# A change to a kernel

A Trainium2 kernel in raw Bass. Each change is traced through the code before it is run; then its result is given, and at the end why.

## The inputs

From the reference program:

~~~python
kernel_name = 'mk_adaln_d1_jaxref_r4_3edea1'
~~~

The reference program's inputs, by name, type and shape:

~~~text
L0_attn_x: float32 [8, 1024, 256]
L0_attn_Wq: float32 [256, 256]
L0_attn_bq: float32 [256]
L0_attn_Wk: float32 [256, 256]
L0_attn_bk: float32 [256]
L0_attn_Wv: float32 [256, 256]
L0_attn_bv: float32 [256]
L0_attn_Wp: float32 [256, 256]
L0_attn_bp: float32 [256]
L0_ffn_wqkv: float32 [2, 256, 1536]
L0_ffn_q_scale: float32 [2, 64]
L0_ffn_k_scale: float32 [2, 64]
L0_ffn_wo: float32 [2, 512, 256]
L0_ffn_ln_g: float32 [2, 256]
L0_ffn_ln_b: float32 [2, 256]
L0_ffn_w1: float32 [2, 256, 1364]
L0_ffn_b1: float32 [2, 1364]
L0_ffn_w2: float32 [2, 682, 256]
L0_ffn_b2: float32 [2, 256]
L0_c: float32 [8, 256]
L0_wmod: float32 [256, 1536]
~~~

## The kernel

This version passes the check below. Parts that the changes do not touch are left out, as marked.

~~~python
from contextlib import ExitStack
import numpy as np
import concourse.bass as bass
from concourse import mybir
F32 = mybir.dt.float32
F32R = mybir.dt.float32r
BF16 = mybir.dt.bfloat16
I32 = mybir.dt.int32
ALU = mybir.AluOpType
ACT = mybir.ActivationFunctionType
AX = mybir.AxisListType
P = 128
B, T, C = 8, 1024, 256
TB = T // P
CK = C // P
# ... lines 16 to 49 left out
    def __init__(self, nc, ctx):
        self.nc, self.ctx, self.all, self.signals = nc, ctx, [], []
# ... lines 52 to 54 left out
def prime(nc, signals):
    with nc.Block() as block:
        @block.sync
        def _(sp):
            for s in signals[0::NENG]:
                sp.sem_inc(s.sem, s.at(0, 0))
        @block.gpsimd
        def _(pool):
            for s in signals[1::NENG]:
                pool.sem_inc(s.sem, s.at(0, 0))
        @block.scalar
        def _(act):
            for s in signals[2::NENG]:
                act.sem_inc(s.sem, s.at(0, 0))
        @block.tensor
        def _(pe):
            for s in signals[3::NENG]:
                pe.sem_inc(s.sem, s.at(0, 0))
        @block.vector
        def _(dve):
            for s in signals[4::NENG]:
                dve.sem_inc(s.sem, s.at(0, 0))
class Signal:
    def __init__(self, sems, nc, name, per, by=1):
        self.sem, self.per, self.by, self.seen = sems.enter_context(nc.semaphore(name)), per, by, 0
        sems.signals.append(self)
    def at(self, i, n):
        return i * (self.per * self.by) + ((self.per + n) * self.by + 1)
    def before(self, i, n):
        return self.at(i, n - self.per)
class Chain(Signal):
    def start(self, eng, i):
        self.eng, self.i, self.seen = eng, i, 0
# ... lines 88 to 99 left out
    chain.step(eng.scalar_tensor_tensor(out=tmp, in0=tmp, scalar=-0.5, in1=v, op0=ALU.mult, op1=ALU.mult))
    return eng.scalar_tensor_tensor(out=y, in0=tmp, scalar=1.5, in1=y, op0=ALU.add, op1=ALU.mult)
# ... lines 102 to 119 left out
        exp_done = sems.enter_context(nc.semaphore("m_exp_done"))
# ... lines 121 to 125 left out
        stored = sems.enter_context(nc.semaphore("m_stored"))
# ... lines 127 to 202 left out
MATRICES = (0, CK, 1, CK + 1)
# ... lines 204 to 223 left out
    closing = [x for g, n in later_groups for x in step_fills(g, n, 0, "closing")]
# ... lines 225 to 227 left out
ORDERS = fill_orders()
SLOT_OF = {what: n % NSLOT for n, (what, _) in enumerate(ORDERS["body"])}
# ... lines 230 to 232 left out
    for what, _ in sorted(ORDERS["body"], key=lambda x: groups_first(x[0]) if x[0][0] in "su" else (0, ())):
# ... lines 234 to 237 left out
COUNT_OF, FILLS_OF = fill_counts()
def fills_before():
    before = {}
    for mode, order in ORDERS.items():
        last = {} if mode == "lead" else {SLOT_OF[what]: (what, at - 1) for what, at in ORDERS["body"]}
        for what, at in order:
# ... lines 244 to 246 left out
FILL_BEFORE = fills_before()
# ... lines 248 to 251 left out
        sig = lambda name, per, by=1: Signal(sems, nc, name, per, by)
        plain = lambda name: sems.enter_context(nc.semaphore(name))
# ... lines 254 to 283 left out
        e_t = sb("a_e_t", [P, 2, 4, 512])
# ... lines 285 to 295 left out
        const_made = plain("a_const_made")
        hi_split = plain("a_w_hi_split")
        lo_split = plain("a_w_lo_split")
# ... lines 299 to 309 left out
        full = {key: sig(f"a_{key[0]}_full{key[1]}", n) for key, n in FILLS_OF.items()}
        read = {key: sig(f"a_{key[0]}_read{key[1]}", n) for key, n in FILLS_OF.items()}
# ... lines 312 to 330 left out
        gated = sig("a_gated", 4)
# ... lines 332 to 340 left out
        f_stored = sig("a_f_stored", 1, 16)
# ... lines 342 to 366 left out
        rows_of = lambda dram, i: dram[i].rearrange("(t p) c -> p t c", p=P)
# ... lines 368 to 646 left out
                def read_of(what, a):
                    _, _, back, k = slot_of(what)
                    pe.wait_ge(back.sem, back.at(a, k + 1))
# ... lines 650 to 740 left out
                def meet_values(g, n, a):
                    half, s = STEPS1[n]
                    lo = max(512 * half, P * s) - 512 * half
                    for pair in range(2):
                        read_of(("s", g, n, pair), a)
                    if g == 0 and s % 2 == 0 and s >= 4 * half:
                        read_of(("v", s // 2), a)
                    if s == 0:
                        pe.wait_ge(out_read.sem, out_read.at(a, 2 * g + half))
                    for h in range(4):
                        mm = pe.matmul(outp[32 * h:32 * h + VW, lo:512], v_t[:, s, 4 * g + h, :],
                                       e_t[:, (g * NSTEP + n) % 2, h, 0:512 - lo],
                                       start=(s == 0), stop=(s == 4 * half + 3))
                    mm.then_inc(values_met.sem, 1)
# ... lines 755 to 1009 left out
NWIN = T // WIN
PAIRS = H2 // 2
NPP = NWIN * PAIRS
INNER = H2 * D2
HID = C * 4 * 2 // 3
HK = -(-HID // P)
# ... lines 1016 to 1019 left out
UNIT = 2
UT = UNIT * WIN
NU = NWIN // UNIT
FIRST = -6
TURN_LAG = 3
MEET_LAG = TURN_LAG + 1
OUT_LAG = MEET_LAG + 1
E_RING = TURN_LAG + 1
# ... lines 1028 to 1031 left out
    return [(0, w), (1, w - 1)] if w % K_RING == 0 else [(0, w - 1), (1, w)]
# ... lines 1033 to 1040 stand in the diff
    freqs = np.arange(T, dtype=f)[:, None] * (f(1.0) / f(10000.0) ** (half / f(D2)))[None, :]
# ... lines 1042 to 1045 left out
    rows = np.stack([cos * scale, sin * scale, cos / scale, sin / scale]).astype(f)
# ... lines 1047 to 1071 stand in the diff
        if pp % PAIRS == PAIRS - 1 and 0 <= (pp + 1) // PAIRS < NWIN:
            slots["t"].append(("kT", (pp + 1) // PAIRS))
# ... lines 1074 to 1078 left out
        for piece, u, m in sorted(MLP_AT.get(pp, ()), key=lambda x: x[0] == "hT"):
# ... lines 1080 to 1084 left out
        if 0 <= pp - MEET_LAG < NPP and (pp - MEET_LAG) % PAIRS == 0:
            slots["ot"].append(("oT", (pp - MEET_LAG) // PAIRS))
        if 0 <= pp - OUT_LAG < NPP and (pp - OUT_LAG) % PAIRS == PAIRS - 1:
# ... lines 1088 to 1093 stand in the diff
                final):
    with ExitStack() as ctx:
        sb = lambda name, shape, dt=F32: ctx.enter_context(nc.sbuf_tensor(f"{pre}_{name}", shape, dt))
        ps = lambda name, shape, dt=F32: ctx.enter_context(nc.psum_tensor(f"{pre}_{name}", shape, dt))
        sig = lambda name, per, by=1: Signal(sems, nc, f"{pre}_{name}", per, by)
        plain = lambda name: sems.enter_context(nc.semaphore(f"{pre}_{name}"))
        part = lambda name, shape: [sb(f"{name}_{x}", shape, F32R) for x in ("hi", "lo")]
        wqkv_p = part("wqkv", [P, CK, 3 * INNER])
        wo_p = part("wo", [P, PAIRS, C])
# ... lines 1103 to 1113 left out
        fl = sb("fl", [P, TB, C])
        fr = sb("fr", [P, TB, C])
        x1_l = sb("x1_l", [P, UNIT, C]) if final else None
        hs = sb("hs", [P, TB, P])
# ... lines 1118 to 1132 left out
        total = sb("total", [P, NPP, 2])
        share = sb("share", [P, NPP, 2])
        e = sb("e", [P, E_RING, 2, 2 * WIN])
        e_t = sb("e_t", [P, 2, 4, WIN])
        o_p = part("o", [P, PAIRS, WIN])
# ... lines 1138 to 1144 left out
        h_t = part("h_t", [P, CK, UT])
# ... lines 1146 to 1150 left out
        full = {n: sig(f"full_{n}", sum(1 for f in fills if f[0] != "oT")) for n, fills in FILLS.items()}
        read = {n: sig(f"read_{n}", len(fills)) for n, fills in FILLS.items()}
        const_made = plain("const_made")
        stage_zero = plain("stage_zero")
        raw_loaded = [plain(f"raw_loaded{n}") for n in range(7)]
        hi_split = plain("hi_split")
        lo_split = plain("lo_split")
# ... lines 1158 to 1163 stand in the diff
        f_hi = sig("f_hi", 4)
# ... lines 1165 to 1172 left out
        rotated = sig("rotated", NWIN)
        exp_done = sig("exp_done", NPP)
        q_hi = sig("q_hi", NWIN)
        k_hi = sig("k_hi", NWIN)
        share_done = sig("share_done", NPP)
        e_done = sig("e_done", NPP)
        pairs_met = sig("pairs_met", NPP)
        o_hi = sig("o_hi", NWIN)
        shifted = sig("shifted", 2 * NWIN - 1, 16)
        normed = sig("normed", NU)
        h_ready = sig("h_ready", 2 * NU)
        h_hi = sig("h_hi", NU)
        h_lo = sig("h_lo", NU)
        gelu_done = sig("gelu_done", HK * NU)
        multiplied = sig("multiplied", 2 * NU)
        hid_hi = sig("hid_hi", 2 * NU)
        hid_lo = sig("hid_lo", 2 * NU)
        b2_added = sig("b2_added", NU)
        gated = sig("gated", NU)
        finished = sig("finished", NU)
        f_stored = [sig(f"f_stored{u}", 1, 16) for u in range(NU)]
# ... lines 1194 to 1197 left out
        def loop(eng, body):
            if turns == 1:
                body(0)
            else:
                with eng.Fori(0, turns) as i:
                    body(i)
# ... lines 1204 to 1209 stand in the diff
        w1_raw = [x[:, 0:2 * HPAD].rearrange("p (a n) -> p a n", a=2) for x in (fr_flat, ag_flat)]
# ... lines 1211 to 1214 left out
        pieces = [(wqkv_raw[n], wqkv_p[0][:, n, :], wqkv_p[1][:, n, :]) for n in range(CK)]
        pieces += [(w1_raw[n], w1_p[0][:, n, :, :], w1_p[1][:, n, :, :]) for n in range(CK)]
        pieces += [(w2_tail, w2_p[0][:, HK - 1, :], w2_p[1][:, HK - 1, :]),
                   (wo_raw, wo_p[0][:, :, :], wo_p[1][:, :, :]),
                   (w2_raw, w2_p[0][:, 0:HK - 1, :], w2_p[1][:, 0:HK - 1, :])]
        W1_PIECE, TAIL_PIECE = CK, 2 * CK
# ... lines 1221 to 1227 stand in the diff
                sp.dma_start(wqkv_raw[n], wqkv[n * P:(n + 1) * P, :]).then_inc(raw_loaded[n], 16)
            for u in range(NU // 2):
                sp.dma_start(fl[:, blocks_of(u), :], rows_of(f_in, 0, u)).then_inc(f_loaded[u // 2].sem, 16)
# ... lines 1231 to 1237 left out
            sp.dma_start(w2_tail[0:HLAST, :], w2[(HK - 1) * P:HID, :]).then_inc(raw_loaded[TAIL_PIECE], 16)
            sp.dma_start(wo_raw, wo.rearrange("(k p) c -> p k c", p=P)).then_inc(raw_loaded[TAIL_PIECE + 1], 16)
            sp.dma_start(w2_raw, w2[0:(HK - 1) * P, :].rearrange("(k p) c -> p k c", p=P))\
              .then_inc(raw_loaded[TAIL_PIECE + 2], 16)
# ... lines 1242 to 1249 stand in the diff
                for a in range(2):
                    sp.dma_start(b1_c[:, a, 0:HK - 1], b1[a * HID:a * HID + (HK - 1) * P]
                                 .rearrange("(m p) -> p m", p=P)).then_inc(small_loaded, 16)
                    sp.dma_start(b1_c[0:HLAST, a, HK - 1:HK], b1[a * HID + (HK - 1) * P:(a + 1) * HID]
                                 .rearrange("(p m) -> p m", m=1)).then_inc(small_loaded, 16)
# ... lines 1255 to 1297 stand in the diff
                pool.memset(raw[:, :, HID:HPAD], 0.0).then_inc(stage_zero, 1)
            pool.memset(fr[:, TB - UNIT:TB, :], 0.0).then_inc(stage_zero, 1)
            pool.memset(hs[:, :, :], 0.0).then_inc(stage_zero, 1)
# ... lines 1301 to 1308 left out
            pool.affine_select(out=ident[:, :], in_=ident[:, :], compare_op=ALU.not_equal, fill=1.0, base=0,
                               pattern=[[-1, P]], channel_multiplier=1).then_inc(const_made, 1)
            m = mask[:, :, :].rearrange("p a (b n) -> p (a b) n", b=2)
            pool.affine_select(out=m[:, 0:4:3, :], in_=m[:, 0:4:3, :], compare_op=ALU.is_ge, fill=MASKED,
                               base=0, pattern=[[0, 2], [1, WIN]], channel_multiplier=-1).then_inc(const_made, 1)
# ... lines 1314 to 1319 stand in the diff
# ... lines 1320 to 1327 left out
            def body(i, closing=False):
# ... lines 1329 to 1333 left out
                def scale_k(w):
                    pool.wait_ge(summed_parts.sem, summed_parts.at(i, 2 * w + 2))
                    pool.wait_ge(inv_done.sem, inv_done.at(i, w + 1))
# ... lines 1337 to 1345 stand in the diff
                def piece_of_mlp(piece, u, m):
# ... lines 1347 to 1354 left out
# ... lines 1355 to 1361 stand in the diff
                        name, n, _ = FILL_AT[(piece, u, m)]
# ... lines 1363 to 1375 stand in the diff
                        if 0 <= pp - 1 < NPP:
# ... lines 1377 to 1383 left out
        def _(act):
# ... lines 1385 to 1387 left out
            act.wait_ge(const_made, n_const - 1)
# ... lines 1389 to 1397 stand in the diff
                    if what == "v":
                        if w >= 3:
                            act.wait_ge(pairs_met.sem, pairs_met.at(i, PAIRS * (w - 1)))
# ... lines 1401 to 1423 left out
                def exponentials(pp):
# ... lines 1425 to 1431 left out
                    ins.then_inc(exp_done.sem, 1)
                def inverse_root(done, k, seeded, out, src, log):
# ... lines 1434 to 1444 stand in the diff
                    if piece == "moments":
                        inverse_root(var_done, u + 2, rstd_seeded, rstd[:, :], var[:, :], var_log[:, :])
                    elif piece == "hT":
                        act.wait_ge(h_ready.sem, h_ready.at(i, 2 * (u + 2)))
                        act.activation(h_t[0][:, :, :], h_scaled[:, :, :], ACT.Copy).then_inc(h_hi.sem, 1)
# ... lines 1450 to 1456 stand in the diff
                        if m == HK - 1:
                            act.preload_act_table_set("natural_log_exp_and_others")
# ... lines 1459 to 1467 stand in the diff
                            for c in range(CK):
                                src, _ = wait_full(("fT", half, c))
                                act.activation(turned[0][:, c, 1 + 512 * half:513 + 512 * half], src[:, :], ACT.Copy)\
                                    .then_inc(f_hi.sem, 1)
# ... lines 1472 to 1477 stand in the diff
# ... lines 1478 to 1499 left out
                    for x in pieces_at(pp, closing):
                        if x[0] != "moments":
# ... lines 1502 to 1512 stand in the diff
                eng.activation(dst, src, ACT.Copy).then_inc(read[name].sem, 1)
            loop(act, body)
        @block.tensor
        def _(pe):
            pe.wait_ge(const_made, n_const - 1)
            def body(i, closing=False):
                def fill(what):
# ... lines 1520 to 1528 stand in the diff
                    return mm
                def turn_f(half):
                    pe.wait_ge(f_loaded[half].sem, f_loaded[half].at(i, 2))
# ... lines 1532 to 1560 left out
                def scores(pp):
# ... lines 1562 to 1566 left out
                    for j, (a, b) in enumerate(((0, 0), (1, 0), (0, 1))):
                        for hh, (slot, done) in enumerate(to):
                            rows = slice(D2 * hh, D2 * (hh + 1))
                            mm = pe.matmul(slot[:, lo:2 * WIN], q_p[a][rows, w % 2, p, :],
                                           k_p[b][rows, p, key_slots(w), :],
# ... lines 1572 to 1579 stand in the diff
                            at = (2 * hh + b) * WIN
# ... lines 1581 to 1592 stand in the diff
                            mm = pe.matmul(bank["ot"][D2 * hh:D2 * (hh + 1), p * WIN:(p + 1) * WIN],
# ... lines 1594 to 1601 stand in the diff
                                   p == 0, p == PAIRS - 1)
                    mm.then_inc(done, 1)
                def piece_of_mlp(piece, u, m):
                    if piece == "hT":
                        pe.wait_ge(normed.sem, normed.at(i, u + 2))
                        slot, done = fill((piece, u, m))
                        for c in range(CK):
                            for t in range(UNIT):
                                at = c * UT + t * P
# ... lines 1611 to 1618 stand in the diff
# ... lines 1619 to 1622 left out
                    elif piece == "w2":
                        slot, done = fill((piece, u, m))
# ... lines 1625 to 1640 stand in the diff
# ... lines 1641 to 1651 left out
                        if pp % PAIRS == 3 and 0 <= (pp + 1) // PAIRS < NWIN:
# ... lines 1653 to 1658 stand in the diff
        @block.vector
        def _(dve):
            for n, (raw, hi, lo) in enumerate(pieces):
                dve.wait_ge(hi_split, n + 1)
                dve.tensor_tensor(lo, raw, hi.bitcast(F32), ALU.subtract).then_inc(lo_split, 1)
            dve.wait_ge(const_made, n_const - 1)
# ... lines 1665 to 1673 stand in the diff
# ... lines 1674 to 1701 left out
                        dve.wait_ge(full["et"].sem, full["et"].at(i, k + 1))
# ... lines 1703 to 1719 left out
                def key_lo(w):
                    src, back = wait_full(("kT", w))
                    dve.wait_ge(k_hi.sem, k_hi.at(i, w + 1))
# ... lines 1723 to 1730 stand in the diff
                    if pp >= 2:
                        dve.wait_ge(pairs_met.sem, pairs_met.at(i, pp - 1))
                    lo = 1 if pp < PAIRS else 0
                    dve.tensor_copy(e_t[:, pp % 2, :, :].rearrange("p (h b) t -> p h b t", h=2)[:, :, lo:, :],
                                    src[:, :].rearrange("p (h b t) -> p h b t", h=2, b=2)[:, :, lo:, :])\
                        .then_inc(back, 1)
                def split_f(half):
                    for c in range(CK):
                        dve.wait_ge(f_hi.sem, f_hi.at(i, CK * half + c + 1))
                        name, _, _ = FILL_AT[("fT", half, c)]
# ... lines 1741 to 1762 stand in the diff
# ... lines 1763 to 1777 left out
                def piece_of_mlp(piece, u, m):
# ... lines 1779 to 1782 left out
                    elif piece == "hT":
                        src, back = wait_full((piece, u, m))
# ... lines 1785 to 1788 left out
# ... lines 1789 to 1797 stand in the diff
                            name, n, _ = FILL_AT[(piece, u, m)]
                            dve.wait_ge(read[name].sem, read[name].at(i, n + 1))
                            dve.sem_inc(multiplied.sem, 1)
                    elif piece == "w2":
                        src, back = wait_full((piece, u, m))
# ... lines 1803 to 1809 left out
                def late_pieces(pp):
# ... lines 1811 to 1817 stand in the diff
                        if pp == FIRST:
# ... lines 1819 to 1824 stand in the diff
                            shares(pp - 1)
                        if pp == 0:
                            dve.memset(var_tmp[:, 0:1], 0.0)
                        if 0 <= pp < NPP:
# ... lines 1829 to 1836 stand in the diff
# ... lines 1837 to 1842 left out
                    if not closing:
# ... lines 1844 to 1849 left out
                        if 0 <= pp - OUT_LAG < NPP and (pp - OUT_LAG) % PAIRS == PAIRS - 1:
# ... lines 1851 to 1858 stand in the diff
_INS = (["L0_attn_x", "L0_c", "L0_wmod"] + ["L0_attn_W" + n for n in "qkvp"] + ["L0_attn_b" + n for n in "qkvp"]
        + ["L0_ffn_" + n for n in ("wqkv", "q_scale", "k_scale", "wo", "ln_g", "ln_b", "w1", "b1", "w2", "b2")])
DEPTH = 2
def stage(nc, program, *args):
    with ExitStack() as ctx:
        sems = Semaphores(nc, ctx)
        program(nc, sems, *args)
        clear(nc, sems.all)
def build(nc, ins, tables, out, turns=B):
# ... lines 1868 to 1879 left out
        final = layer == DEPTH - 1
# ... lines 1881 to 1897 left out
~~~

## The check

Each version is built for the chip and then run in the instruction-level simulator with its race detector on. The run must end, and the outputs must be finite and agree with the reference within bounds. A version can fail by a data race, a semaphore race, a deadlock, NaN or inf, wrong values, a read of memory that it has not written, or a refusal by the build. The simulator fills memory that was never written with NaN and refuses most reads of bytes that still belong to an earlier tile.

## Change 1, to the kernel above

~~~diff
--- before.py
+++ after.py
@@ -1033,8 +1033,10 @@
 def key_slots(w):
     slots = [u % K_RING for _, u in key_blocks(w)]
     return slice(slots[0], slots[-1] + 1, max(slots[-1] - slots[0], 1))
-STEPS = NPP + OUT_LAG
-F_LATER = FIRST + 3
+SPAN = NPP - FIRST
+F_LATER = 2
+def carried(pp):
+    return pp + SPAN if pp + SPAN < NPP + OUT_LAG else None
 def rotary_tables():
     f = np.float32
     half = np.arange(0, D2, 2, dtype=f)
@@ -1047,25 +1049,34 @@
     return np.ascontiguousarray(rows.reshape(4, NWIN, P, D2).transpose(0, 2, 1, 3)).reshape(4, T, D2)
 def plan_mlp():
     plan = {}
-    put = lambda step, *piece: plan.setdefault(step, []).append(piece)
-    for u, s in ((-1, FIRST), (0, 13), (1, 21), (2, 29)):
+    put = lambda step, piece, u, m: plan.setdefault(step if step < NPP else step - SPAN, [])\
+        .append((piece, u if step < NPP else u - NU, m))
+    for u, s in ((-1, 1), (0, 13), (1, 21), (2, 29)):
         put(s, "moments", u, None)
         put(s + 1, "norm", u, None)
         put(s + 2, "hT", u, None)
         for m in range(HK):
             put(s + 3, "ag", u, m)
         put(s + 4, "product", u, None)
-        put(s + 5 + int(u < 0), "w2", u, None)
-    assert max(plan) < STEPS and sum(len(x) for x in plan.values()) == NU * (5 + HK)
+        put(s + 5, "w2", u, None)
+    assert max(plan) < NPP and sum(len(x) for x in plan.values()) == NU * (5 + HK)
     return plan
 MLP_AT = plan_mlp()
 def plan_fills():
     slots = {name: [] for name in ("p", "t", "s0", "s1", "et", "ot", "m0", "m1")}
     n_m = 0
-    for pp in range(FIRST, STEPS):
+    for pp in range(FIRST, NPP):
         if pp in (FIRST, F_LATER):
-            slots["et"].append(("fT", int(pp == F_LATER), 0))
-            slots["ot"].append(("fT", int(pp == F_LATER), 1))
+            for c, name in enumerate(("et", "ot") if pp == F_LATER else ("s0", "s1")):
+                slots[name].append(("fT", int(pp == F_LATER), c))
+        late = carried(pp)
+        if late is not None:
+            if late - TURN_LAG < NPP:
+                slots["et"].append(("et", late - TURN_LAG))
+            if late - MEET_LAG < NPP and (late - MEET_LAG) % PAIRS == 0:
+                slots["ot"].append(("oT", (late - MEET_LAG) // PAIRS))
+            if (late - OUT_LAG) % PAIRS == PAIRS - 1:
+                slots["t"].append(("wo", (late - OUT_LAG) // PAIRS))
         for what, step in (("q", -6), ("k", -5), ("v", 0)):
             if (pp - step) % PAIRS == 0 and 0 <= (pp - step) // PAIRS < NWIN:
                 slots["p"].append((what, (pp - step) // PAIRS))
@@ -1088,6 +1099,7 @@
             slots["t"].append(("wo", (pp - OUT_LAG) // PAIRS))
     return slots
 FILLS = plan_fills()
+LATE_FILLS = {("et", pp) for pp in range(NPP - TURN_LAG, NPP)} | {("oT", NWIN - 1), ("wo", NWIN - 2), ("wo", NWIN - 1)}
 FILL_AT = {f: (name, n, sum(1 for x in fills[:n] if x[0] != "oT"))
            for name, fills in FILLS.items() for n, f in enumerate(fills)}
 def layer_stage(nc, sems, pre, f_in, f_out, tables, wqkv, qs, ks, wo, lg, lb, w1, b1, w2, b2, mod_dram, x1_dram, turns,
@@ -1158,6 +1170,7 @@
         small_loaded = plain("small_loaded")
         tab_loaded = plain("tab_loaded")
         tab_made = plain("tab_made")
+        stores_met = plain("stores_met")
         f_loaded = [sig(f"f_loaded{half}", 2, 16) for half in range(2)]
         gate_loaded = sig("gate_loaded", 1, 16)
         x1_loaded = sig("x1_loaded", NU, 16)
@@ -1204,6 +1217,10 @@
             body(turns, closing=True)
         def pieces_at(pp, closing):
             return [x for x in MLP_AT.get(pp, ()) if x[1] < 0 or not closing]
+        def item_at(signal, i, n, ago):
+            return signal.at(i, n - ago * signal.per)
+        def fill_at(signal, i, n, what, ago):
+            return item_at(signal, i, n + 1, ago - int(what in LATE_FILLS))
         sample_before = lambda i, closing: turns - 1 if closing or turns == 1 else (i + (turns - 1)) % turns
         blocks_of = lambda u: slice(UNIT * (u % NU), UNIT * (u % NU) + UNIT)
         rows_of = lambda dram, i, u: dram[i, UT * (u % NU):UT * (u % NU + 1), :].rearrange("(t p) c -> p t c", p=P)
@@ -1221,7 +1238,7 @@
         n_loads = [2 if W1_PIECE <= n < TAIL_PIECE else 1 for n in range(len(pieces))]
         NSMALL = 2 + 4 + 1
         NTAB = 4 + 2
-        n_const = 8 + int(final)
+        n_const = 14 + int(final)
         @block.sync
         def _(sp):
             for n in range(CK):
@@ -1242,8 +1259,10 @@
             for n in range(4):
                 sp.dma_start(tab[:, n // 2, n % 2, :, :], tables[n].rearrange("(p w) d -> p w d", p=P))\
                   .then_inc(tab_loaded, 16)
-            for u in range(NU // 2, NU):
+            for u in range(NU // 2, NU - 1):
                 sp.dma_start(fl[:, blocks_of(u), :], rows_of(f_in, 0, u)).then_inc(f_loaded[u // 2].sem, 16)
+            if final:
+                sp.dma_start(x1_l[:, :, :], rows_of(x1_dram, turns - 1, -2)).then_inc(x1_loaded.sem, 16)
             with nc.allow_non_contiguous_dma(reason="vectors that go one value to a partition"):
                 sp.dma_start(ln_g[:, :], lg.rearrange("(k p) -> p k", p=P)).then_inc(small_loaded, 16)
                 sp.dma_start(ln_b[:, :], lb.rearrange("(k p) -> p k", p=P)).then_inc(small_loaded, 16)
@@ -1255,43 +1274,48 @@
             sp.dma_start(b2_r[:, 0, :], b2.partition_broadcast(P)).then_inc(small_loaded, 16)
             def body(i, closing=False):
                 before = sample_before(i, closing)
-                if final:
-                    sp.wait_ge(finished.sem, finished.before(i, NU))
-                    sp.dma_start(x1_l[:, :, :], rows_of(x1_dram, before, -1)).then_inc(x1_loaded.sem, 16)
-                for pp in range(FIRST, STEPS):
-                    if not closing and 0 <= pp - OUT_LAG < NPP and (pp - OUT_LAG) % PAIRS == PAIRS - 1:
+                def shift(w, ago):
+                    _, n, _ = FILL_AT[("wo", w)]
+                    sp.wait_ge(read["t"].sem, fill_at(read["t"], i, n, ("wo", w), ago))
+                    sp.dma_start(hs[1:P, w, :], fr[0:P - 1, w, P:C]).then_inc(shifted.sem, 16)
+                    if w + 1 < NWIN:
+                        sp.dma_start(hs[0:1, w + 1, :], fr[P - 1:P, w, P:C]).then_inc(shifted.sem, 16)
+                def load_unit(u, sample):
+                    sp.dma_start(fl[:, blocks_of(u), :], rows_of(f_in, sample, u)).then_inc(f_loaded[u // 2].sem, 16)
+                for pp in range(FIRST, NPP):
+                    late = carried(pp)
+                    if late is not None and (late - OUT_LAG) % PAIRS == PAIRS - 1:
+                        shift((late - OUT_LAG) // PAIRS, 1)
+                        if late == NPP + OUT_LAG - 1 and not closing:
+                            load_unit(NU - 1, i)
+                    if not closing and 0 <= pp - OUT_LAG and (pp - OUT_LAG) % PAIRS == PAIRS - 1:
                         w = (pp - OUT_LAG) // PAIRS
-                        _, n, _ = FILL_AT[("wo", w)]
-                        sp.wait_ge(read["t"].sem, read["t"].at(i, n + 1))
-                        sp.dma_start(hs[1:P, w, :], fr[0:P - 1, w, P:C]).then_inc(shifted.sem, 16)
-                        if w + 1 < NWIN:
-                            sp.dma_start(hs[0:1, w + 1, :], fr[P - 1:P, w, P:C]).then_inc(shifted.sem, 16)
+                        shift(w, 0)
                         if w % UNIT == UNIT - 1:
-                            u = w // UNIT
-                            nxt = 0 if turns == 1 else (i + 1) % turns
-                            sp.dma_start(fl[:, blocks_of(u), :], rows_of(f_in, nxt, u))\
-                              .then_inc(f_loaded[u // 2].sem, 16)
+                            load_unit(w // UNIT, 0 if turns == 1 else (i + 1) % turns)
                     for piece, u, m in pieces_at(pp, closing):
                         if piece != "w2":
                             continue
                         name, n, _ = FILL_AT[(piece, u, m)]
                         if final:
-                            sp.wait_ge(finished.sem, finished.at(i, u + 2))
+                            sp.wait_ge(finished.sem, finished.at(i, u + 3))
                         else:
                             sp.wait_ge(read[name].sem, read[name].at(i, n + 1))
+                            sp.sem_inc(stores_met, 1)
                         sp.dma_start(rows_of(f_out, before if u < 0 else i, u), fr[:, blocks_of(u), :])\
                           .then_inc(f_stored[u % NU].sem, 16)
-                        if final and not closing:
+                        if final and u == -2:
+                            sp.dma_start(x1_l[:, :, :], rows_of(x1_dram, before, -1)).then_inc(x1_loaded.sem, 16)
+                        elif final and not closing:
                             if u == -1:
                                 sp.dma_start(gate_r[:, 0, :], mod_dram[i, NMOD - 1, :].partition_broadcast(P))\
                                   .then_inc(gate_loaded.sem, 16)
-                            if u + 1 < NU - 1:
-                                sp.dma_start(x1_l[:, :, :], rows_of(x1_dram, i, u + 1)).then_inc(x1_loaded.sem, 16)
+                            sp.dma_start(x1_l[:, :, :], rows_of(x1_dram, i, u + 1)).then_inc(x1_loaded.sem, 16)
             loop(sp, body)
             for u in range(NU):
-                sp.wait_ge(f_stored[u].sem, f_stored[u].at(turns, int(u == NU - 1)))
+                sp.wait_ge(f_stored[u].sem, f_stored[u].at(turns, int(u >= NU - 2)))
             for half in range(2):
-                sp.wait_ge(f_loaded[half].sem, f_loaded[half].at(turns, 2))
+                sp.wait_ge(f_loaded[half].sem, f_loaded[half].at(turns, 2 - half))
         @block.gpsimd
         def _(pool):
             for raw in w1_raw:
@@ -1314,6 +1338,12 @@
             pool.affine_select(out=m[:, 1:3, :], in_=m[:, 1:3, :], compare_op=ALU.is_ge,
                                fill=MASKED, base=0, pattern=[[0, 2], [-1, WIN]], channel_multiplier=1)\
                 .then_inc(const_made, 1)
+            pool.memset(e[:, E_RING - 1, :, :], 0.0).then_inc(const_made, 1)
+            pool.memset(total[:, :, :], 1.0).then_inc(const_made, 1)
+            pool.memset(e_t[:, :, :, :], 0.0).then_inc(const_made, 1)
+            pool.memset(fl[:, TB - UNIT:TB, :], 0.0).then_inc(const_made, 1)
+            for x in h_t:
+                pool.memset(x[:, :, :].bitcast(F32), 0.0).then_inc(const_made, 1)
             pool.wait_ge(tab_loaded, 16 * NTAB)
             for a in range(2):
                 scales = qk_scale[:, a, :].rearrange("p (r d) -> p r d", r=2)
@@ -1337,9 +1367,9 @@
                     pool.tensor_tensor(qk_rot[:, 1, :, :], qk_rot[:, 1, :, :],
                                        inv[:, w, H2:2 * H2].unsqueeze(2).broadcast_to([P, H2, D2]), ALU.mult)\
                         .then_inc(rotated.sem, 1)
-                def share_out(pp):
+                def share_out(pp, ago=0):
                     lo = WIN if pp < PAIRS else 0
-                    pool.wait_ge(share_done.sem, share_done.at(i, pp + 1))
+                    pool.wait_ge(share_done.sem, item_at(share_done, i, pp + 1, ago))
                     weights = e[:, pp % E_RING, :, lo:]
                     pool.tensor_tensor(weights, weights, share[:, pp, :].unsqueeze(2)
                                        .broadcast_to([P, 2, 2 * WIN - lo]), ALU.mult).then_inc(e_done.sem, 1)
@@ -1355,7 +1385,7 @@
                     elif piece == "product":
                         for half in range(2):
                             ms = slice(HK // 2 * half, HK // 2 * (half + 1))
-                            pool.wait_ge(hid_hi.sem, hid_hi.at(i, 2 * (u + 1) + half + 1))
+                            pool.wait_ge(hid_hi.sem, hid_hi.at(i, 2 * (u + 2) + half + 1))
                             pool.tensor_tensor(hid_p[1][:, ms, :], ag[:, ms, 0, :], hid_p[0][:, ms, :].bitcast(F32),
                                                ALU.subtract).then_inc(hid_lo.sem, 1)
                     elif piece == "w2" and final:
@@ -1363,13 +1393,15 @@
                         pool.wait_ge(read[name].sem, read[name].at(i, n + 1))
                         if u >= 0:
                             pool.wait_ge(gate_loaded.sem, gate_loaded.at(i, 1))
-                        pool.wait_ge(x1_loaded.sem, x1_loaded.at(i, u + 2))
+                        pool.wait_ge(x1_loaded.sem, x1_loaded.at(i, u + 3))
                         rows = fr[:, blocks_of(u), :]
                         pool.tensor_tensor(rows, rows, gate_r[:, :, :].broadcast_to([P, UNIT, C]), ALU.mult)\
                             .then_inc(gated.sem, 1)
-                        pool.wait_ge(gated.sem, gated.at(i, u + 2))
+                        pool.wait_ge(gated.sem, gated.at(i, u + 3))
                         pool.tensor_tensor(rows, rows, x1_l[:, :, :], ALU.add).then_inc(finished.sem, 1)
-                for pp in range(FIRST, STEPS):
+                for pp in range(FIRST, NPP):
+                    if carried(pp) == NPP:
+                        share_out(NPP - 1, ago=1)
                     if not closing:
                         if pp % PAIRS == 1 and (pp + 3) // PAIRS < NWIN:
                             rotate((pp + 3) // PAIRS)
@@ -1389,9 +1421,9 @@
             act.preload_act_table_set("natural_log_exp_and_others")
             def body(i, closing=False):
                 act_steps.start(act, i)
-                def wait_full(what):
+                def wait_full(what, ago=0):
                     name, n, k = FILL_AT[what]
-                    act.wait_ge(full[name].sem, full[name].at(i, k + 1))
+                    act.wait_ge(full[name].sem, fill_at(full[name], i, k, what, ago))
                     return bank[name], read[name].sem
                 def take_projected(what, w):
                     src, back = wait_full((what, w))
@@ -1434,11 +1466,10 @@
                     act.wait_ge(done.sem, done.at(i, k))
                     act_steps.step(act.activation(log, src, ACT.Ln))
                     act.activation(out, log, ACT.Exp, scale=-0.5).then_inc(seeded.sem, 1)
-                def values_hi(w):
-                    act.wait_ge(pairs_met.sem, pairs_met.at(i, PAIRS * (w + 1)))
+                def values_hi(w, ago=0):
+                    act.wait_ge(pairs_met.sem, item_at(pairs_met, i, PAIRS * (w + 1), ago))
                     if w:
-                        _, _, k = FILL_AT[("wo", w - 1)]
-                        act.wait_ge(full["t"].sem, full["t"].at(i, k + 1))
+                        wait_full(("wo", w - 1), ago)
                     act.activation(o_p[0][:, :, :].rearrange("p a t -> p (a t)"), bank["ot"][:, :], ACT.Copy)\
                         .then_inc(o_hi.sem, 1)
                 def piece_of_mlp(piece, u, m):
@@ -1450,7 +1481,7 @@
                     elif piece == "ag":
                         if m == 0:
                             act.preload_act_table(ACT.Gelu)
-                            act.wait_ge(multiplied.sem, multiplied.at(i, 2 * (u + 1)))
+                            act.wait_ge(multiplied.sem, multiplied.at(i, 2 * (u + 2)))
                         src, _ = wait_full((piece, u, m))
                         act.activation(ag[:, m, 1, :], src[:, UT:2 * UT], ACT.Gelu, bias=b1_c[:, 1, m:m + 1])\
                             .then_inc(gelu_done.sem, 1)
@@ -1459,9 +1490,10 @@
                     elif piece == "product":
                         for half in range(2):
                             ms = slice(HK // 2 * half, HK // 2 * (half + 1))
-                            act.wait_ge(multiplied.sem, multiplied.at(i, 2 * (u + 1) + half + 1))
+                            act.wait_ge(multiplied.sem, multiplied.at(i, 2 * (u + 2) + half + 1))
                             act.activation(hid_p[0][:, ms, :], ag[:, ms, 0, :], ACT.Copy).then_inc(hid_hi.sem, 1)
-                for pp in range(FIRST, STEPS):
+                for pp in range(FIRST, NPP):
+                    late = carried(pp)
                     if not closing:
                         if pp in (FIRST, F_LATER):
                             half = int(pp == F_LATER)
@@ -1472,6 +1504,12 @@
                         if pp == FIRST:
                             act.wait_ge(lo_split, len(pieces))
                             act.wait_ge(small_loaded, 16 * NSMALL)
+                    if late is not None:
+                        if late - TURN_LAG < NPP:
+                            take_turned(act, i, late - TURN_LAG, ago=1)
+                        if (late - MEET_LAG) % PAIRS == PAIRS - 1:
+                            values_hi((late - MEET_LAG) // PAIRS, ago=1)
+                    if not closing:
                         if pp % PAIRS == 2 and (pp + 6) // PAIRS < NWIN:
                             take_projected("q", (pp + 6) // PAIRS)
                         if pp % PAIRS == 3 and (pp + 5) // PAIRS < NWIN:
@@ -1502,11 +1540,11 @@
                             piece_of_mlp(*x)
                 if not closing:
                     act_steps.end()
-            def take_turned(eng, i, pp):
+            def take_turned(eng, i, pp, ago=0):
                 name, n, k = FILL_AT[("et", pp)]
-                eng.wait_ge(full[name].sem, full[name].at(i, k + 1))
+                eng.wait_ge(full[name].sem, fill_at(full[name], i, k, ("et", pp), ago))
                 if pp >= 2:
-                    eng.wait_ge(pairs_met.sem, pairs_met.at(i, pp - 1))
+                    eng.wait_ge(pairs_met.sem, item_at(pairs_met, i, pp - 1, ago))
                 lo = 1 if pp < PAIRS else 0
                 dst = e_t[:, pp % 2, :, :].rearrange("p (h b) t -> p h b t", h=2)[:, :, lo:, :]
                 src = bank[name][:, :].rearrange("p (h b t) -> p h b t", h=2, b=2)[:, :, lo:, :]
@@ -1520,9 +1558,9 @@
                     name, n, _ = FILL_AT[what]
                     pe.wait_ge(read[name].sem, read[name].at(i, n))
                     return bank[name], full[name].sem
-                def read_of(what):
+                def read_of(what, ago=0):
                     name, n, _ = FILL_AT[what]
-                    pe.wait_ge(read[name].sem, read[name].at(i, n + 1))
+                    pe.wait_ge(read[name].sem, fill_at(read[name], i, n, what, ago))
                 def three(out, lhs, rhs, first, last):
                     for j, (a, b) in enumerate(((0, 0), (0, 1), (1, 0))):
                         mm = pe.matmul(out, lhs(a), rhs(b), start=(first and j == 0), stop=(last and j == 2))
@@ -1572,8 +1610,8 @@
                                            start=(j == 0), stop=(j == 2))
                             if j == 2:
                                 mm.then_inc(done, 1)
-                def turn_weights(pp):
-                    pe.wait_ge(e_done.sem, e_done.at(i, pp + 1))
+                def turn_weights(pp, ago=0):
+                    pe.wait_ge(e_done.sem, item_at(e_done, i, pp + 1, ago))
                     slot, done = fill(("et", pp))
                     for hh in range(2):
                         for b in range(1 if pp < PAIRS else 0, 2):
@@ -1581,12 +1619,12 @@
                             mm = pe.transpose(slot[:, at:at + WIN], e[:, pp % E_RING, hh, b * WIN:(b + 1) * WIN],
                                               ident[:, :])
                     mm.then_inc(done, 1)
-                def meet_values(pp):
+                def meet_values(pp, ago=0):
                     w, p = pp // PAIRS, pp % PAIRS
-                    read_of(("et", pp))
+                    read_of(("et", pp), ago)
                     if p == 0:
                         slot, _ = fill(("oT", w))
-                        read_of(("v", w))
+                        read_of(("v", w), ago)
                     first = 1 if w == 0 else 0
                     for hh in range(2):
                         for b, u in key_blocks(w):
@@ -1594,8 +1632,8 @@
                                            v[:, u % 3, 2 * p + hh, :], e_t[:, pp % 2, 2 * hh + b, :],
                                            start=(b == first), stop=(b == 1))
                     mm.then_inc(pairs_met.sem, 1)
-                def project_out(w):
-                    read_of(("oT", w))
+                def project_out(w, ago=0):
+                    read_of(("oT", w), ago)
                     slot, done = fill(("wo", w))
                     for p in range(PAIRS):
                         mm = three(slot[:, 0:C], lambda a: o_p[a][:, p, :], lambda b: wo_p[b][:, p, :],
@@ -1611,8 +1649,6 @@
                                 mm = pe.transpose(slot[:, at:at + P], hn[:, t, c * P:(c + 1) * P], ident[:, :])
                         mm.then_inc(done, 1)
                     elif piece == "ag":
-                        if u < 0 and m == 0:
-                            pe.wait_ge(lo_split, len(pieces))
                         pe.wait_ge(h_lo.sem, h_lo.at(i, u + 2))
                         slot, done = fill((piece, u, m))
                         for a in range(2):
@@ -1625,16 +1661,25 @@
                         for t in range(UNIT):
                             for m in range(HK):
                                 if t == 0 and m % (HK // 2) == 0:
-                                    pe.wait_ge(hid_lo.sem, hid_lo.at(i, 2 * (u + 1) + m // (HK // 2) + 1))
+                                    pe.wait_ge(hid_lo.sem, hid_lo.at(i, 2 * (u + 2) + m // (HK // 2) + 1))
                                 mm = three(slot[:, t * C:(t + 1) * C], lambda a: hid_p[a][:, m, t * P:(t + 1) * P],
                                            lambda b: w2_p[b][:, m, :], m == 0, m == HK - 1)
                         mm.then_inc(done, 1)
-                for pp in range(FIRST, STEPS):
+                for pp in range(FIRST, NPP):
+                    late = carried(pp)
                     if not closing:
                         if pp in (FIRST, F_LATER):
                             turn_f(int(pp == F_LATER))
                         if pp == FIRST:
                             pe.wait_ge(lo_split, CK)
+                    if late is not None:
+                        if late - TURN_LAG < NPP:
+                            turn_weights(late - TURN_LAG, ago=1)
+                        if late - MEET_LAG < NPP:
+                            meet_values(late - MEET_LAG, ago=1)
+                        if late == NPP + OUT_LAG - 1:
+                            project_out(NWIN - 1, ago=1)
+                    if not closing:
                         if pp % PAIRS == 2 and (pp + 6) // PAIRS < NWIN:
                             project("q", (pp + 6) // PAIRS)
                         if pp % PAIRS == 3 and (pp + 5) // PAIRS < NWIN:
@@ -1653,6 +1698,9 @@
                             turn_qk("kT", (pp + 1) // PAIRS)
                         if 0 <= pp - OUT_LAG < NPP and (pp - OUT_LAG) % PAIRS == PAIRS - 1:
                             project_out((pp - OUT_LAG) // PAIRS)
+                    if late == NPP:
+                        pe.wait_ge(lo_split, len(pieces))
+                        project_out(NWIN - 2, ago=1)
                     for x in sorted(pieces_at(pp, closing), key=lambda x: x[0] == "hT"):
                         piece_of_mlp(*x)
             loop(pe, body)
@@ -1665,9 +1713,9 @@
             def body(i, closing=False):
                 dve_steps.start(dve, i)
                 step = dve_steps.step
-                def wait_full(what):
+                def wait_full(what, ago=0):
                     name, n, k = FILL_AT[what]
-                    dve.wait_ge(full[name].sem, full[name].at(i, k + 1))
+                    dve.wait_ge(full[name].sem, fill_at(full[name], i, k, what, ago))
                     return bank[name], read[name].sem
                 def sum_squares(w):
                     dve.wait_ge(squared.sem, squared.at(i, w + 1))
@@ -1723,8 +1771,8 @@
                     hi, lo = (x[:, :, w % K_RING, :] for x in k_p)
                     dve.tensor_tensor(lo, src[:, :].rearrange("p (a t) -> p a t", a=PAIRS), hi.bitcast(F32),
                                       ALU.subtract).then_inc(back, 1)
-                def shares(pp):
-                    dve.wait_ge(exp_done.sem, exp_done.at(i, pp + 1))
+                def shares(pp, ago=0):
+                    dve.wait_ge(exp_done.sem, item_at(exp_done, i, pp + 1, ago))
                     dve.reciprocal(share[:, pp, :], total[:, pp, :]).then_inc(share_done.sem, 1)
                 def take_turned(pp):
                     src, back = wait_full(("et", pp))
@@ -1741,22 +1789,22 @@
                         cols = slice(1 + 512 * half, 513 + 512 * half)
                         dve.tensor_tensor(turned[1][:, c, cols], bank[name][:, :], turned[0][:, c, cols].bitcast(F32),
                                           ALU.subtract).then_inc(read[name].sem, 1)
-                def values_lo(w):
-                    dve.wait_ge(o_hi.sem, o_hi.at(i, w + 1))
+                def values_lo(w, ago=0):
+                    dve.wait_ge(o_hi.sem, item_at(o_hi, i, w + 1, ago))
                     dve.tensor_tensor(o_p[1][:, :, :].rearrange("p a t -> p (a t)"), bank["ot"][:, :],
                                       o_p[0][:, :, :].rearrange("p a t -> p (a t)").bitcast(F32), ALU.subtract)\
                         .then_inc(read["ot"].sem, 1)
-                def add_attention(w):
-                    src, back = wait_full(("wo", w))
+                def add_attention(w, ago=0):
+                    src, back = wait_full(("wo", w), ago)
                     stored = f_stored[w // UNIT]
-                    dve.wait_ge(stored.sem, stored.at(i, 1) if w // UNIT == NU - 1 else stored.at(i, 0))
+                    dve.wait_ge(stored.sem, stored.at(i, int(w // UNIT == NU - 2)))
                     dve.tensor_tensor(fr[:, w, :], src[:, 0:C], fl[:, w, :], ALU.add).then_inc(back, 1)
                 def moments(u):
                     w = UNIT * (u % NU)
-                    _, n, _ = FILL_AT[("wo", w + UNIT - 1)]
-                    count = lambda signal, n: signal.before(i, n) if u < 0 else signal.at(i, n)
-                    dve.wait_ge(read["t"].sem, count(read["t"], n + 1))
-                    dve.wait_ge(shifted.sem, count(shifted, min(2 * (w + UNIT), 2 * NWIN - 1)))
+                    last = ("wo", w + UNIT - 1)
+                    _, n, _ = FILL_AT[last]
+                    dve.wait_ge(read["t"].sem, fill_at(read["t"], i, n, last, int(u < 0)))
+                    dve.wait_ge(shifted.sem, item_at(shifted, i, min(2 * (w + UNIT), 2 * NWIN - 1), int(u < 0)))
                     for t in range(UNIT):
                         dve.bn_stats(stats[:, t, 0, :], fr[:, w + t, 0:P])
                         ins = dve.bn_stats(stats[:, t, 1, :], hs[:, w + t, :])
@@ -1789,9 +1837,9 @@
                         dve.sem_inc(back, 1)
                     elif piece == "ag":
                         if m == 0:
-                            dve.wait_ge(hid_lo.sem, hid_lo.at(i, 2 * (u + 1)))
+                            dve.wait_ge(hid_lo.sem, hid_lo.at(i, 2 * (u + 2)))
                         src, back = wait_full((piece, u, m))
-                        dve.wait_ge(gelu_done.sem, gelu_done.at(i, HK * (u + 1) + m + 1))
+                        dve.wait_ge(gelu_done.sem, gelu_done.at(i, HK * (u + 2) + m + 1))
                         dve.scalar_tensor_tensor(out=ag[:, m, 0, :], in0=src[:, 0:UT], scalar=b1_c[:, 0, m:m + 1],
                                                  in1=ag[:, m, 1, :], op0=ALU.add, op1=ALU.mult).then_inc(back, 1)
                         if m % (HK // 2) == HK // 2 - 1:
@@ -1811,7 +1859,10 @@
                     for x in pieces_at(pp, closing):
                         if x[0] in ("w2", "moments", "norm", "hT"):
                             piece_of_mlp(*x)
-                for pp in range(FIRST, STEPS):
+                for pp in range(FIRST, NPP):
+                    late = carried(pp)
+                    if late == NPP:
+                        shares(NPP - 1, ago=1)
                     if not closing:
                         if pp in (FIRST, F_LATER):
                             split_f(int(pp == F_LATER))
@@ -1819,6 +1870,12 @@
                             dve.wait_ge(const_made, n_const)
                             dve.wait_ge(tab_made, 4)
                             dve.wait_ge(small_loaded, 16 * NSMALL)
+                    if late is not None:
+                        if (late - MEET_LAG) % PAIRS == PAIRS - 1:
+                            values_lo((late - MEET_LAG) // PAIRS, ago=1)
+                        if (late - OUT_LAG) % PAIRS == PAIRS - 1:
+                            add_attention((late - OUT_LAG) // PAIRS, ago=1)
+                    if not closing:
                         if 0 <= pp < NPP:
                             scores_met(pp)
                         if 0 <= pp - 1 < NPP:
@@ -1829,8 +1886,6 @@
                             row_tops(pp)
                         if pp % PAIRS == 2 and 0 <= (pp + 2) // PAIRS < NWIN:
                             query_lo((pp + 2) // PAIRS)
-                    if pp < 0:
-                        late_pieces(pp)
                     if closing:
                         activated(pp, 0, 3)
                     else:
@@ -1851,8 +1906,7 @@
                             add_attention((pp - OUT_LAG) // PAIRS)
                         if pp % PAIRS == 1 and (pp + 3) // PAIRS < NWIN:
                             inverse_norms((pp + 3) // PAIRS)
-                    if pp >= 0:
-                        late_pieces(pp)
+                    late_pieces(pp)
                 if not closing:
                     dve_steps.end()
             loop(dve, body)
~~~

### Trace

1. The diff, hunk by hunk.
- Constants: `STEPS` goes; `SPAN = NPP - FIRST`, `F_LATER = 2`, `carried` arrive.
- `plan_mlp`: unit -1 starts at step 1; steps from NPP on wrap with `u - NU`.
- `plan_fills`: first fT fills move to s0/s1; late et, oT, wo fills lead the et, ot, t lists. `LATE_FILLS`, `item_at`, `fill_at` follow.
- `stores_met` is new; `n_const` goes from 8 to 14 (plus `final`).
- SP: fl blocks 6 and 7 are no longer preloaded; x1_l is preloaded; shifts, stores and end waits are re-indexed.
- Pool: six `const_made` memsets (e slot 3, total, e_t, fl tail, both h_t); `share_out` gets `ago`.
- ACT, PE, DVE: late blocks with `ago=1`; counts go from `u + 1` to `u + 2`; the PE's `lo_split` wait moves.

2. Step numbers. NWIN = 8, NU = 4, HK = 6 and, from `pp % PAIRS == 3` and the window arithmetic, PAIRS = 4, NPP = 32. SPAN is 38 and OUT_LAG is 5. `carried` gives -6→32, -5→33, -4→34, -3→35, -2→36, then None. So et 29, 30, 31 are turned at -6, -5, -4; values meet for 28 to 31 at -6 to -3; wo 6 runs at -6 and wo 7 at -2. `LATE_FILLS` names just et 29–31, oT 7, wo 6 and wo 7. The lists agree.

3. Do the shifted counts line up? `at(i, n)` is `i*per + per + n + 1`, and prime supplies `at(0, 0)`. For wo 6, `fill_at(..., ago=1)` subtracts `1 - 1 = 0` turns, so it is this turn's first t fill. For oT 6, not late, it subtracts one turn: n = 8 of per 9, so `at(0, 9 - 9)`, which prime meets. The waits close in turn 0 and in the closing turn, as the late blocks are outside `if not closing`.

4. MLP order. Unit 2: moments 29, norm 30, hT 31; then ag 32→-6, product 33→-5, w2 34→-4, with u = -2. Ag order in a turn is -2, -1, 0, 1, so `2 * (u + 2)` and `HK * (u + 2)` start at 0. hT order is -1, 0, 1, 2, so `h_ready.at(i, 2 * (u + 2))` gives 2, 4, 6, 8. For ag of -2, `h_lo.at(i, u + 2)` is `at(i, 0)`: the previous turn's hT. Counts agree.

5. fl and the stores. `load_unit(NU - 1, i)` follows `shift(7, 1)`, which waits for the read of wo 7, after both late `add_attention` calls. Half 1 then sees unit 2 preloaded and unit 3 loaded in turn; `turn_f(1)` is at step 2, after -2. At the end half 1 is short by one, which `at(turns, 2 - half)` states. `f_stored`: unit 2 (blocks 4, 5) is stored at -4 and rewritten by wo 4 later, so `int(w // UNIT == NU - 2)` is needed; unit 3 is stored at step 6, after the add, so 0. This closes.

6. x1_l, final layer: preloaded once, then loaded after each `finished` of u = -2, -1, 0, 1: four per turn. Pool waits `x1_loaded.at(i, u + 3)`, i.e. 1 to 4. `finished.at(i, u + 3)` precedes each reload. It closes. `stores_met` has no waiter among the printed lines, and only SP increments it there.

7. PSUM sharing: fT(0) moves to s0/s1 at -6, before scores 0 at step 0; fT(1) sits in et/ot at step 2, after the late fills and before et 0 at step 3. Each fill waits for `read[name].at(i, n)`. At step 2 the last late oT read was by `values_lo(7)` at -3. Closed.

8. Turn 0 operands. What has been written before the first late block? `shares(31)` reads total, filled with 1.0. `share_out(31)` reads e slot 3, filled. `meet_values(28)` reads e_t, filled. `turn_weights(29)` reads e slot 1, `meet_values(28)` reads v, and `project_out(6)` reads o_p at -6, while `values_hi(7)` writes o_p only at -3. No printed memset covers e slots 1 and 2, v or o_p. The raw staging views may occupy some of them: `wqkv_raw` would fit three e slots. Those definitions are left out, so this remains open, with o_p the most doubtful.

9. Are the new memsets ordered before their readers? Counts: the last printed `const_made` increments are e, total, e_t, fl, then `for x in h_t:` hi, then lo. The printed order makes h_t lo increment number n_const, if the unseen Pool lines 1320–1327 add none after it.

DVE, before its loop: `dve.wait_ge(const_made, n_const - 1)`, then `n_const` at FIRST. The early `shares(31)` needs only total, several increments earlier. The fl tail is read by `add_attention(6)` after the full wait. These two close.

The PE has only `pe.wait_ge(const_made, n_const - 1)`. That covers e, e_t and h_t hi, but does it cover h_t lo?

10. The PE's first ag runs at pp = -6 of turn 0, u = -2, m = 0, where `three`-style products use both h_t parts. Its waits beforehand:
- `h_lo.at(0, 0)`, met by prime.
- The fill of the m slot, `read` at n = 0 for the first fill, met by prime.
- `lo_split`, `len(pieces)`: DVE increments made before its constant waits.
- turn_f: `f_loaded`, from SP loads.
- Late items: `e_done.at(0, -2)`, reads of et 28 and v 7 at earlier-turn counts, oT 6, all met by prime.
- project "q" 0: the fT read comes from `split_f`, which DVE issues ahead of its `n_const` wait.

None of these descends from the completion of Pool's last memset. The next thing on Pool that could carry it, `share_out(31)` and its `e_done`, is awaited by `turn_weights(31)` only at -4. DVE signals issued after its `n_const` wait reach the PE first through later fills. The architecture page of the Trainium skill says engines synchronise only through semaphores, so, if the unseen Pool lines add no increment after h_t lo, matmul reads of h_t lo are unordered with `pool.memset(x[:, :, :].bitcast(F32), 0.0)`.

11. Could timing hide it? `lo_split` for all pieces takes many DMAs, so the zeros have probably landed. That does not create an order for a race detector. Before the change, the printed last constant was half of the mask; DVE's full wait sits ahead of `scores_met`, and no printed PE operand is the mask, so `n_const - 1` was sufficient there. If the unseen Pool lines add no increment after it, the change put a PE operand in the last position.

12. Weighing. The counts, wraps, stores and PSUM reuse close. The strongest fault is the PE's read of h_t lo, one increment short, on every schedule in turn 0, subject to the hidden Pool lines. The possible read of unwritten o_p ranks second because its staging is unseen. The forecast is a data race between Pool's final memset and the first ag matmuls.

Verdict before the run: it fails with a data race (chance of passing: 29 in 100).

### Result

The version read memory that it had not written, or went out of bounds.

~~~text
RuntimeError: Attempt to read data for sbuf tensor b0_o_hi (id: 95) accessed memory that's potentially conflicting with
  - a_v_t (line 250, 
~~~

## Trying a fix

Step 8: `b0_o_hi` (id 95) is `o_p[0]`, unwritten at `project_out(6)`; `a_v_t` is the conflicting tensor, cut after line 250. Both parts need zeros. Step 3's slip: `prime` overcounts signals carrying late items: 1, 1, 4, 1 and 3.

~~~diff
--- before.py
+++ after.py
@@ -58,22 +58,23 @@
         def _(sp):
             for s in signals[0::NENG]:
-                sp.sem_inc(s.sem, s.at(0, 0))
+                sp.sem_inc(s.sem, s.at(0, -s.late))
         @block.gpsimd
         def _(pool):
             for s in signals[1::NENG]:
-                pool.sem_inc(s.sem, s.at(0, 0))
+                pool.sem_inc(s.sem, s.at(0, -s.late))
         @block.scalar
         def _(act):
             for s in signals[2::NENG]:
-                act.sem_inc(s.sem, s.at(0, 0))
+                act.sem_inc(s.sem, s.at(0, -s.late))
         @block.tensor
         def _(pe):
             for s in signals[3::NENG]:
-                pe.sem_inc(s.sem, s.at(0, 0))
+                pe.sem_inc(s.sem, s.at(0, -s.late))
         @block.vector
         def _(dve):
             for s in signals[4::NENG]:
-                dve.sem_inc(s.sem, s.at(0, 0))
+                dve.sem_inc(s.sem, s.at(0, -s.late))
 class Signal:
+    late = 0
     def __init__(self, sems, nc, name, per, by=1):
         self.sem, self.per, self.by, self.seen = sems.enter_context(nc.semaphore(name)), per, by, 0
@@ -1193,4 +1194,6 @@
         o_hi = sig("o_hi", NWIN)
         shifted = sig("shifted", 2 * NWIN - 1, 16)
+        for signal, late in ((share_done, 1), (e_done, 1), (pairs_met, 4), (o_hi, 1), (shifted, 3)):
+            signal.late = late
         normed = sig("normed", NU)
         h_ready = sig("h_ready", 2 * NU)
@@ -1239,5 +1242,5 @@
         NSMALL = 2 + 4 + 1
         NTAB = 4 + 2
-        n_const = 14 + int(final)
+        n_const = 16 + int(final)
         @block.sync
         def _(sp):
@@ -1343,5 +1346,5 @@
             pool.memset(e_t[:, :, :, :], 0.0).then_inc(const_made, 1)
             pool.memset(fl[:, TB - UNIT:TB, :], 0.0).then_inc(const_made, 1)
-            for x in h_t:
+            for x in o_p + h_t:
                 pool.memset(x[:, :, :].bitcast(F32), 0.0).then_inc(const_made, 1)
             pool.wait_ge(tab_loaded, 16 * NTAB)
@@ -1553,5 +1556,5 @@
         @block.tensor
         def _(pe):
-            pe.wait_ge(const_made, n_const - 1)
+            pe.wait_ge(const_made, n_const)
             def body(i, closing=False):
                 def fill(what):
~~~

Two `o_p` memsets raise `n_const` by two; the PE waits for all. Lower primes let `values_hi(7)`, `share_out(31)` and `moments(-1)` wait for the late items themselves, while previous-turn waits remain met. No space is added. The risks are hidden MLP counts such as `b2_added`, hidden staging in `o_p`, and an unprinted wait that assumes the old prime. Chance of passing: 62 in 100.

The patched version passed the check.

The run confirms that the read is cured; the patched version was not run on a chip. Zeros are written and counted before the PE starts, and the late work stays. The higher PE wait and the lower primes were tested only together with the memsets, so neither is proven alone. The PE gives up starting before the last memset. Zeroing `o_p` on another engine should also do, if the PE waits for increments that those memsets make (not run).

## Why change 1 failed

The rule comes from the check's text: a version can fail by a read of memory that it has not written. Before the change, `project_out(w)` ran in the turn that made its operand, so `read_of(("oT", w))` counted the read by `values_lo(w)` in that same turn. With `ago=1` in turn 0, that count for `("oT", 6)` is already supplied by `prime`.

The second rule: a prime may count only what is not incremented later. It comes from `at` and `prime`; no run shows that fault.

On a chip, by the code, this garbage reaches only rows of `before` (sample `turns - 1`), which the closing pass stores again. This read alone is therefore likely an objection of the checker only (not run).

The trace in hindsight. Step 8 reached the place and then dropped it: "No printed memset covers e slots 1 and 2, v or o_p", left open because staging might cover it. The diff itself fills `h_t`, `e_t` and `total` for this same early pass, while the printed lines write `o_p` only in `values_hi` and `values_lo`, both later than `project_out(6)` in turn 0; that pointed to `o_p` before the run.

Steps 10 to 12 made the h_t lo race the forecast and ranked o_p second. On the PE, `project_out(6)` stands ahead of the first ag matmuls, so the refusal could come first whatever the later order. The patched version raises the PE's wait together with the rest. "On every schedule" was too strong for a fault subject to the hidden Pool lines.

Step 3 closed too early as well. A wait that prime meets is no proof, because the late items also increment: in turn 0 `share_done`, `e_done` and `o_hi` gain one each, `pairs_met` four and `shifted` three beyond a prime of `at(0, 0)`. Later waits on them can pass early. Step 10 repeats it where it has `e_done` "awaited by `turn_weights(31)` only at -4": that wait is `at(0, 0)` too, which prime meets. Step 12's statement that the counts close falls with step 3.

To carry over. When work from the end of a loop turn is carried into the start of the next, list every buffer that the first turn's carried work reads, with its first writer, and check whether the carried work also increments semaphores whose prime already counts it.
